# A change to a kernel

A Trainium2 kernel in raw Bass. Each change is traced through the code before it is run; then its result is given, and at the end why.

## The inputs

From the reference program:

~~~python
kernel_name = 'mk_conv_seq_d1_conv_nhwc96_23ea7d'
_drawn_inputs = setup_inputs
def setup_inputs(seed: int = 0):
    np.random.seed(seed)
    _w = jnp.asarray
    def _rec_inputs():
        import jax
        import jax.numpy as jnp
        _gk = jax.random.key(seed)
        x = -0.0002221 + 1 * jax.random.normal(jax.random.fold_in(_gk, 1), (4, 256, 256, 96), jnp.float32)
        return x
    x = _rec_inputs()
    def _L0_conv_setup():
        import jax, jax.numpy as jnp
        import numpy as np
        EMBED = 96
        HEADS = 3
        KD = EMBED // HEADS
        WIN = 8
        SHIFT = 4
        EPS = 1e-06
        def _ln(x, g, b):
            m = jnp.mean(x, axis=-1, keepdims=True)
            v = jnp.mean(jnp.square(x - m), axis=-1, keepdims=True)
            return (x - m) * jax.lax.rsqrt(v + EPS) * g + b
        key = jax.random.key(seed)
        ks = jax.random.split(key, 8)
        d = EMBED
        s = 0.02
        def rn(k, shape):
            return jax.random.normal(k, shape, jnp.float32) * s
        return {'x': jax.random.normal(ks[0], (4, 256, 256, d), jnp.float32), 'ln1_g': jnp.ones((d,), jnp.float32), 'ln1_b': jnp.zeros((d,), jnp.float32), 'wq': rn(ks[1], (d, HEADS, KD)), 'bq': jnp.zeros((HEADS, KD), jnp.float32), 'wk': rn(ks[2], (d, HEADS, KD)), 'bk': jnp.zeros((HEADS, KD), jnp.float32), 'wv': rn(ks[3], (d, HEADS, KD)), 'bv': jnp.zeros((HEADS, KD), jnp.float32), 'wo': rn(ks[4], (HEADS, KD, d)), 'bo': jnp.zeros((d,), jnp.float32), 'ln2_g': jnp.ones((d,), jnp.float32), 'ln2_b': jnp.zeros((d,), jnp.float32), 'w1': rn(ks[5], (d, 4 * d)), 'b1': jnp.zeros((4 * d,), jnp.float32), 'w2': rn(ks[6], (4 * d, d)), 'b2': jnp.zeros((d,), jnp.float32)}
    _L0_conv_all = _L0_conv_setup()
    _L0_conv_in = {k: v for k, v in _L0_conv_all.items() if k in ('ln1_g', 'ln1_b', 'wq', 'bq', 'wk', 'bk', 'wv', 'bv', 'wo', 'bo', 'ln2_g', 'ln2_b', 'w1', 'b1', 'w2', 'b2', )}
    del _L0_conv_all
    return {
        "x": x,
        "L0_conv_ln1_g": _L0_conv_in["ln1_g"],
        "L0_conv_ln1_b": _L0_conv_in["ln1_b"],
        "L0_conv_wq": _L0_conv_in["wq"],
        "L0_conv_bq": _L0_conv_in["bq"],
        "L0_conv_wk": _L0_conv_in["wk"],
        "L0_conv_bk": _L0_conv_in["bk"],
        "L0_conv_wv": _L0_conv_in["wv"],
        "L0_conv_bv": _L0_conv_in["bv"],
        "L0_conv_wo": _L0_conv_in["wo"],
        "L0_conv_bo": _L0_conv_in["bo"],
        "L0_conv_ln2_g": _L0_conv_in["ln2_g"],
        "L0_conv_ln2_b": _L0_conv_in["ln2_b"],
        "L0_conv_w1": _L0_conv_in["w1"],
        "L0_conv_b1": _L0_conv_in["b1"],
        "L0_conv_w2": _L0_conv_in["w2"],
        "L0_conv_b2": _L0_conv_in["b2"],
    }
def setup_inputs(seed=0):
    import zlib
    import numpy as np
    out = dict(_drawn_inputs(seed))
    spreads = {'L0_conv_ln1_g': (1.0, 0.6),
     'L0_conv_ln1_b': (0.0, 0.8),
     'L0_conv_bq': (0.0, 0.8),
     'L0_conv_bk': (0.0, 0.8),
     'L0_conv_bv': (0.0, 0.372),
     'L0_conv_bo': (0.0, 0.1),
     'L0_conv_ln2_g': (1.0, 0.6),
     'L0_conv_ln2_b': (0.0, 0.8),
     'L0_conv_b1': (0.0, 0.423),
     'L0_conv_b2': (0.0, 0.1)}
    factors = {'L0_conv_wq': 8.0, 'L0_conv_wk': 8.0, 'L0_conv_wv': 8.0}
    for name, (base, spread) in spreads.items():
        noise = np.random.default_rng([zlib.crc32(name.encode()), seed]).standard_normal(out[name].shape)
        drawn = base * np.exp(spread * noise) if base else spread * noise
        out[name] = jnp.asarray(drawn.astype(out[name].dtype))
    for name, factor in factors.items():
        out[name] = (out[name] * factor).astype(out[name].dtype)
    return out
~~~

## The kernel

This version passes the check below. Parts that the changes do not touch are left out, as marked.

~~~python
from contextlib import ExitStack
import concourse.bass as bass
from concourse import mybir
FP32 = mybir.dt.float32
FP32R = mybir.dt.float32r
ALU = mybir.AluOpType
ACT = mybir.ActivationFunctionType
AXIS = mybir.AxisListType
IMAGES, HEIGHT, WIDTH, C = 4, 256, 256, 96
HEADS, KD, WIN, SHIFT = 3, 32, 8, 4
F = 4 * C
FCHUNKS = F // 128
EPS = 1e-6
SCALE = KD ** -0.5
P = 128
WROWS = IMAGES * HEIGHT // WIN
UNITS = 2 * WROWS
WINDOWS = WIDTH // WIN // 2
WT = WIN * WIN
TOK = WINDOWS * WT
TILES = TOK // P
QUADS = WINDOWS // 4
BATCH = 16
BATCH_ROWS = BATCH // 2
BATCHES = UNITS // BATCH
SLOTS = 2 * BATCH
ROW = WIDTH * C
SEG = WIN * C
ONES = C
LOAD_DMAS = (2, 6)
SHARES = TOK // 2
GROUP = 4 * C
SPLIT_STEPS = ((0, 0), (1, 0), (0, 1))
PART = QUADS
def swin_block(nc, x, ln1_g, ln1_b, wq, bq, wk, bk, wv, bv, wo, bo, ln2_g, ln2_b, w1, b1, w2, b2, out):
    x_rows = x.rearrange("b (g r) w c -> (b g) r (w c)", r=SHIFT)
    out_rows = out.rearrange("b (g r) w c -> (b g) r (w c)", r=SHIFT)
    with ExitStack() as ctx:
        def sb(name, *shape, dtype=FP32):
            return ctx.enter_context(nc.sbuf_tensor(name, list(shape), dtype))
        def sb_split(name, *shape):
            return [sb(f"{name}_{half}", *shape, dtype=FP32R) for half in ("upper", "lower")]
        def sem(name):
            return ctx.enter_context(nc.semaphore(name))
        stream = sb("stream", P, SLOTS, SEG)
        normed1 = sb("normed1", P, TILES, C)
        normed2 = sb("normed2", P, TILES, C)
        hT = sb("hT", P, TOK)
        hT_split = sb_split("hT", P, TOK)
# ... lines 50 to 52 left out
        probs = sb("probs", P, 2, HEADS, 2 * PART, WT)
        probsT = sb("probsT", P, HEADS, QUADS, P)
        oT = sb("oT", P, TOK)
        h2T = sb_split("h2T", P, TOK)
        gelu = sb("gelu", P, FCHUNKS, TOK)
        qkv_raw = sb("qkv_raw", C, 3, C)
        qkv_w = sb("qkv_w", P, 3, C)
        qk_split = sb_split("qk_split", P, 2, C)
        wo_w = sb("wo_w", P, C)
        w1_raw = sb("w1_raw", C, F)
        w1_w = sb("w1_w", P, F)
        w1_split = sb_split("w1_split", P, F)
        w2_w = sb("w2_w", P, FCHUNKS, C)
        b2_all = sb("b2_all", P, C)
        ln_cols = sb("ln_cols", C, 4)
        bias_rows = sb("bias_rows", P, 3 * C + F)
        ident = sb("ident", P, P)
        eps_col = sb("eps_col", P, 1)
        stats = [sb(f"stats{i}", P, TILES, 6) for i in (1, 2)]
# ... lines 72 to 87 left out
        psum = ctx.enter_context(nc.psum_tensor("psum", [P, 8, 512], FP32))
        S_BANKS = ((0, 1, 2), (5, 6, 7))
        PT_BANKS = (3, 4, 0)
        T_BANKS = (3, 4)
        QK_BANKS = (3, 4, 2, 5)
        PV_BANKS = (0, 1)
        V_BANKS = (3, 4)
        O_BANKS = (6, 7)
        T2_BANKS = (0, 1)
        UP_BANKS = ((0, 2, 1), (3, 4, 5))
        DOWN_BANKS = (6, 7)
        weights_in = sem("weights_in")
        consts_set = sem("consts_set")
        passed = sem("passed")
        ident_zeroed = sem("ident_zeroed")
        rows_cleared = sem("rows_cleared")
        bias_folded = sem("bias_folded")
        weights_ready = sem("weights_ready")
# ... lines 106 to 109 left out
        max_step = sem("max_step")
        copy_step = sem("copy_step")
        centre_step = sem("centre_step")
        upper_step = sem("upper_step")
        split_step = sem("split_step")
        log1_step = sem("log1_step")
        log2_step = sem("log2_step")
# ... lines 117 to 137 left out
        rstd2_ready = sem("rstd2_ready")
        ln2_ready = sem("ln2_ready")
        b2_added = sem("b2_added")
        t2_done = sem("t2_done")
        h2T_copied = sem("h2T_copied")
        up_done = sem("up_done")
        gelu_done = sem("gelu_done")
        down_done = sem("down_done")
        mlp_added = sem("mlp_added")
        N_WEIGHT_DMAS = 15
        LN_STEPS = 6
        block = ctx.enter_context(nc.Block())
        def wait_apart(eng, semaphore, count):
            eng.wait_ge(semaphore, count)
            eng.sem_inc(passed, 1)
        def pieces(row, half):
# ... lines 154 to 158 left out
            for part, group in ((0, upper), (1, lower)):
# ... lines 160 to 162 left out
                else:
# ... lines 164 to 166 left out
                    yield group, 0, edge, 1, SHIFT * C, SHIFT * C
        def dram_and_sbuf(rows, row, half, slot):
            for group, col, first, n, width, at in pieces(row, half):
                dram = rows[group, :, col:col + n * width].rearrange("r (w e) -> w r e", e=width)
                yield dram, stream[first:first + 4 * n, slot, at:at + width]
        @block.sync
        def _(sp):
            for i, w in enumerate((wq, wk, wv)):
                sp.dma_start(qkv_raw[:, i, :], w.rearrange("c h d -> c (h d)")).then_inc(weights_in, 16)
            for i, b in enumerate((bq, bk, bv)):
                sp.dma_start(bias_rows[ONES:ONES + 1, i * C:(i + 1) * C],
                             b.rearrange("(a h) d -> a (h d)", a=1)).then_inc(weights_in, 16)
            sp.dma_start(bias_rows[ONES:ONES + 1, 3 * C:3 * C + F],
                         b1.rearrange("(a n) -> a n", a=1)).then_inc(weights_in, 16)
            sp.dma_start(w1_raw[:, :], w1).then_inc(weights_in, 16)
            for i, col in enumerate((ln1_g, ln1_b, ln2_g, ln2_b)):
                sp.dma_start(ln_cols[:, i:i + 1], col.rearrange("(c a) -> c a", a=1)).then_inc(weights_in, 16)
            sp.dma_start(w2_w[:, :, :], w2.rearrange("(j p) c -> p j c", p=P)).then_inc(weights_in, 16)
            sp.dma_start(b2_all[:, :], b2.partition_broadcast(P)).then_inc(weights_in, 16)
            sp.dma_start(wo_w[0:C, :], wo.rearrange("h d c -> (h d) c")).then_inc(weights_in, 16)
            def load(row, source_row, half):
                if not (isinstance(row, int) and row == 0):
                    wait_apart(sp, x_loaded[half], 16 * LOAD_DMAS[half] * row)
                slot = (2 * row + half) % SLOTS if isinstance(row, int) else (2 * row + half) & (SLOTS - 1)
                for dram, sbuf in dram_and_sbuf(x_rows, source_row, half, slot):
                    sp.dma_start(sbuf, dram).then_inc(x_loaded[half], 16)
            def store(row, half):
                wait_apart(sp, mlp_added, 2 * (2 * row + half + 1) + 1)
                slot = (2 * row + half) & (SLOTS - 1)
                for dram, sbuf in dram_and_sbuf(out_rows, row, half, slot):
                    sp.dma_start(dram, sbuf).then_inc(stored, 16)
            def store_batch(batch_row):
                with sp.Fori(0, BATCH_ROWS) as r:
                    for half in (0, 1):
                        store(batch_row + r, half)
                wait_apart(sp, stored, 16 * sum(LOAD_DMAS) * (batch_row + BATCH_ROWS))
            for half in (0, 1):
                load(0, 0, half)
            with sp.Fori(1, 2 * BATCH_ROWS) as row:
                for half in (0, 1):
                    load(row, row, half)
            with sp.Fori(0, BATCHES - 2) as b:
                store_batch(b * BATCH_ROWS)
                with sp.Fori(0, BATCH_ROWS) as r:
                    for half in (0, 1):
                        row = b * BATCH_ROWS + r + 2 * BATCH_ROWS
                        load(row, row, half)
            store_batch((BATCHES - 2) * BATCH_ROWS)
            for row, half in ((0, 0), (0, 1), (1, 0)):
                load(BATCHES * BATCH_ROWS + row, row, half)
            store_batch((BATCHES - 1) * BATCH_ROWS)
        @block.gpsimd
        def _(pool):
            nc.gpsimd.memset(ident[:, :], 0.0).then_inc(ident_zeroed, 1)
            pool.wait_ge(ident_zeroed, 1)
            nc.gpsimd.affine_select(out=ident[:, :], in_=ident[:, :], compare_op=ALU.not_equal, fill=1.0,
                                    base=0, pattern=[[-1, P]], channel_multiplier=1).then_inc(consts_set, 1)
            def normalise_probs(u, buffer):
                for h in range(HEADS):
                    if h != 1:
                        pool.wait_ge(inv_ready, 2 * u + (1 if h == 0 else 2))
                    block_h = probs[:, buffer, h, :, :]
                    inv = prob_inv[:, h, :].unsqueeze(2).to_broadcast((P, 2 * PART, WT))
                    nc.gpsimd.tensor_tensor(block_h, block_h, inv, ALU.mult).then_inc(probs_ready, 1)
            def unite_hT(u):
                pool.wait_ge(hT_copied, 2 * (u + 1))
                if not (isinstance(u, int) and u == 0):
                    pool.wait_ge(v_done, 2 * u)
                nc.gpsimd.tensor_tensor(hT[0:C, :], hT_split[0][0:C, :], hT_split[1][0:C, :], ALU.add)\
                    .then_inc(hT_united, 1)
            def normalise2(b):
                u = b * BATCH
                def per_tile(stat):
                    return stat[:, 0, :].unsqueeze(2).to_broadcast((P, TILES, C))
                pool.wait_ge(rstd2_ready, u + 1)
                nc.gpsimd.tensor_tensor(normed2[:, :, :],
                                        stream[:, u & (SLOTS - 1), :].rearrange("p (t c) -> p t c", c=C),
                                        per_tile(mean2), ALU.subtract).then_inc(centre_step, 1)
                pool.wait_ge(centre_step, b + 1)
                nc.gpsimd.tensor_tensor(normed2[:, :, :], normed2[:, :, :], per_tile(rstd2), ALU.mult)\
                    .then_inc(ln2_ready, 1)
            def add_b2(u):
                pool.wait_ge(ln2_ready, u + 1)
                now = stream[:, u & (SLOTS - 1), :].rearrange("p (t c) -> p t c", c=C)
                nc.gpsimd.tensor_tensor(now, now, b2_all[:, :].unsqueeze(1).to_broadcast((P, TILES, C)),
                                        ALU.add).then_inc(b2_added, 1)
            pool.wait_ge(weights_in, 16 * (N_WEIGHT_DMAS + 1))
            unite_hT(0)
            unite_hT(1)
            normalise_probs(0, 0)
            with pool.Fori(0, BATCHES) as b:
                batch = b * BATCH
                unite_hT(batch + 2)
                normalise_probs(batch + 1, 1)
                unite_hT(batch + 3)
                normalise2(b)
                normalise_probs(batch + 2, 0)
                with pool.Fori(1, BATCH_ROWS) as r:
                    for half in (0, 1):
                        u = batch + 2 * r + half
                        unite_hT(u + 2)
                        normalise_probs(u + 1, 1 - half)
                with pool.Fori(0, BATCH) as j:
                    add_b2(batch + j)
        @block.tensor
        def _(pe):
            pe.wait_ge(weights_in, 16 * (N_WEIGHT_DMAS + 1))
            nc.tensor.matmul(psum[ONES:ONES + 1, 0, 0:3 * C], ln_cols[:, 1:2],
                             qkv_raw[:, :, :].rearrange("c i n -> c (i n)"), start=True, stop=True)
            nc.tensor.matmul(psum[ONES:ONES + 1, 1, 0:F], ln_cols[:, 3:4], w1_raw[:, :],
                             start=True, stop=True).then_inc(bias_folded, 1)
            pe.wait_ge(weights_ready, 6)
            pe.wait_ge(consts_set, 4)
            def transpose_rows(normed, banks, g, done):
                for t in range(TILES // 2):
                    last = nc.tensor.transpose(psum[0:C, banks[g], t * P:(t + 1) * P],
                                               normed[:, g * (TILES // 2) + t, :], ident[:, :])
                last.then_inc(done, 1)
            def transpose1(u, g, steady):
                if g == 0:
                    pe.wait_ge(ln1_ready, u + 1)
                if steady:
                    pe.wait_ge(v_copied, 2 * (u - 1) + g + 1)
                transpose_rows(normed1, T_BANKS, g, t1_done)
# ... lines 291 to 303 left out
            def project_v(u):
                pe.wait_ge(hT_united, u + 1)
                for n in range(TILES):
                    if n % 4 == 0:
                        pe.wait_ge(qk_copied, 4 * u + n // 4 + 1)
                    last = nc.tensor.matmul(psum[:, V_BANKS[n // 4], (n % 4) * C:(n % 4 + 1) * C],
                                            hT[:, n * P:(n + 1) * P], qkv_w[:, 2, :],
                                            start=True, stop=True)
                    if n % 4 == 3:
                        last.then_inc(v_done, 1)
# ... lines 314 to 367 left out
            def project_qk_and_attend(u, buffer):
                project_qk(u + 2, 0, True)
                project_qk(u + 2, 1, True)
                pe.wait_ge(pt_copied, HEADS * (u + 1))
                wait_apart(pe, exp_done, 2 * HEADS * (u + 1) + 2)
                attend(0, buffer)
                attend(1, buffer)
                project_qk(u + 2, 2, True)
                attend(2, buffer)
                attend(3, buffer)
                project_qk(u + 2, 3, True)
            def project_out(u, g):
                if g == 0:
                    pe.wait_ge(oT_copied, 2 * (u + 1))
                pe.wait_ge(exp_done, 2 * HEADS * (u + 1) + 5 + g)
                for t in range(TILES // 2):
                    c = g * (TILES // 2) + t
                    last = nc.tensor.matmul(psum[:, O_BANKS[g], t * C:(t + 1) * C],
                                            oT[:, c * P:(c + 1) * P], wo_w[:, :], start=True, stop=True)
                last.then_inc(o_done, 1)
            def attention_step(u, half, first):
                score_and_transpose(u, half, first)
                project_qk_and_attend(u, half)
                project_v(u + 2)
                project_out(u, 0)
            def transpose2(u, steady):
                pe.wait_ge(ln2_ready, u + 1)
                if steady:
                    pe.wait_ge(gelu_done, 2 * FCHUNKS * u - FCHUNKS)
                for g in range(2):
                    transpose_rows(normed2, T2_BANKS, g, t2_done)
            def up(u, part, steady):
                pe.wait_ge(h2T_copied, 2 * u + 1 + part)
                if part and steady:
                    pe.wait_ge(gelu_done, 2 * FCHUNKS * u)
                for j in range(FCHUNKS):
                    if part == 0 and j == 2:
                        pe.wait_ge(h2T_copied, 2 * u + 2)
                    for step, (w, h) in enumerate(SPLIT_STEPS):
                        last = nc.tensor.matmul(psum[:, UP_BANKS[part][j], :],
                                                w1_split[w][:, j * P:(j + 1) * P],
                                                h2T[h][:, part * SHARES:(part + 1) * SHARES],
                                                start=(step == 0), stop=(step == 2))
                    last.then_inc(up_done, 1)
            def down(u, part, steady):
                pe.wait_ge(gelu_done, 2 * FCHUNKS * u + FCHUNKS * (part + 1))
                if steady:
                    pe.wait_ge(mlp_added, 2 * u + part)
                for t in range(TILES // 2):
                    c = part * (TILES // 2) + t
                    for j in range(FCHUNKS):
                        last = nc.tensor.matmul(psum[:, DOWN_BANKS[part], t * C:(t + 1) * C],
                                                gelu[:, j, c * P:(c + 1) * P], w2_w[:, j, :],
                                                start=(j == 0), stop=(j == FCHUNKS - 1))
                last.then_inc(down_done, 1)
            def mlp_step(u, first, last):
                up(u, 1, not first)
                if not last:
                    transpose2(u + 1, True)
                down(u, 0, not first)
                if not last:
                    up(u + 1, 0, True)
                down(u, 1, not first)
            for g in range(2):
                transpose1(0, g, False)
            for n in range(4):
# ... lines 434 to 444 left out
            with pe.Fori(0, BATCHES) as b:
# ... lines 446 to 449 left out
                    for half in (0, 1):
                        attention_step(batch + 2 * r + half, half, False)
                project_out(batch + BATCH - 1, 1)
                transpose2(batch, False)
                pe.wait_ge(exp_done, 2 * HEADS * (batch + BATCH + 1))
                pe.wait_ge(qk_copied, 4 * (batch + BATCH + 2))
                pe.wait_ge(v_copied, 2 * (batch + BATCH + 2))
                up(batch, 0, False)
                pe.wait_ge(attn_added, 2 * (batch + BATCH))
                mlp_step(batch, True, False)
                with pe.Fori(1, BATCH - 1) as j:
                    mlp_step(batch + j, False, False)
                mlp_step(batch + BATCH - 1, False, True)
                pe.wait_ge(gelu_done, 2 * FCHUNKS * (batch + BATCH))
        @block.scalar
        def _(act):
            def log1_of(u):
                act.wait_ge(ln1_step, LN_STEPS * (u + 1))
                nc.scalar.activation(log_var[0][:, :], sq_dev[0][:, :], ACT.Ln, bias=eps_col[:, :],
                                     scale=1.0 / C).then_inc(log1_step, 1)
            def rstd1_of(u):
                act.wait_ge(log1_step, u + 1)
                nc.scalar.activation(rstd1[:, :], log_var[0][:, :], ACT.Exp, scale=-0.5).then_inc(rstd1_ready, 1)
            def log2_of(u):
                act.wait_ge(ln2_step, LN_STEPS * (u + 1))
                nc.scalar.activation(log_var[1][:, :], sq_dev[1][:, :], ACT.Ln, bias=eps_col[:, :],
                                     scale=1.0 / C).then_inc(log2_step, 1)
            def rstd2_of(u):
                act.wait_ge(log2_step, u + 1)
                nc.scalar.activation(rstd2[:, u & (BATCH - 1), :], log_var[1][:, :], ACT.Exp, scale=-0.5)\
                    .then_inc(rstd2_ready, 1)
# ... lines 481 to 488 left out
            def copy_qk(u, n):
                act.wait_ge(qk_done, 4 * u + n + 1)
                group, which = divmod(n, 2)
                nc.scalar.activation((qT, kT)[which][:, group * SHARES:(group + 1) * SHARES],
                                     psum[0:C, QK_BANKS[n], :], ACT.Copy).then_inc(qk_copied, 1)
            def copy_probsT(u, h):
                act.wait_ge(pt_done, HEADS * u + h + 1)
                nc.scalar.activation(probsT[:, h, :, :].rearrange("p q k -> p (q k)"),
                                     psum[:, PT_BANKS[h], :], ACT.Copy).then_inc(pt_copied, 1)
            def copy_v(u, buffer):
                for g in range(2):
                    act.wait_ge(v_done, 2 * u + g + 1)
                    nc.scalar.activation(v[:, buffer, 2 * g:2 * g + 2, :, :].rearrange("p q w c -> p (q w c)"),
                                         psum[:, V_BANKS[g], 0:GROUP], ACT.Copy).then_inc(v_copied, 1)
            def exps(u, buffer, part, h):
                act.wait_ge(bias_ready, 2 * u + part + 1)
                for t in range(PART):
                    tile = PART * part + t
                    last = nc.scalar.activation(
                        probs[:, buffer, h, tile, :],
                        psum[:, S_BANKS[part][h], t * WT:(t + 1) * WT], ACT.Exp,
                        bias=exp_bias[:, h, tile:tile + 1], scale=SCALE,
                        accum_out=prob_sum[:, h, tile:tile + 1])
                last.then_inc(exp_done, 1)
            def attention_step(u, half, first):
                other = 1 - half
                copy_hT_upper(u + 2)
                act.wait_ge(inv_ready, 2 * (u + 1))
                exps(u + 1, other, 0, 0)
                copy_probsT(u, 0)
                exps(u + 1, other, 0, 1)
                copy_probsT(u, 1)
                copy_probsT(u, 2)
                if not first:
                    log2_of(u - 1)
                exps(u + 1, other, 0, 2)
                if not first:
                    rstd2_of(u - 1)
                copy_qk(u + 2, 0)
                copy_qk(u + 2, 1)
                exps(u + 1, other, 1, 0)
                exps(u + 1, other, 1, 1)
                log1_of(u + 3)
                copy_qk(u + 2, 2)
                rstd1_of(u + 3)
                copy_qk(u + 2, 3)
                exps(u + 1, other, 1, 2)
                copy_v(u + 2, half)
            def gelus(u, part):
                for j in range(FCHUNKS):
                    act.wait_ge(up_done, 2 * FCHUNKS * u + FCHUNKS * part + j + 1)
                    nc.scalar.activation(gelu[:, j, part * SHARES:(part + 1) * SHARES],
                                         psum[:, UP_BANKS[part][j], :], ACT.Gelu).then_inc(gelu_done, 1)
            act.wait_ge(rows_cleared, 5)
            act.dma_start(wo_w[ONES:ONES + 1, :], bo.rearrange("(a n) -> a n", a=1)).then_inc(weights_in, 16)
            act.wait_ge(consts_set, 4)
            nc.scalar.preload_act_table_set("natural_log_exp_and_others")
            log1_of(0)
# ... lines 547 to 562 left out
            with act.Fori(0, BATCHES) as b:
# ... lines 564 to 570 left out
                log2_of(batch + BATCH - 1)
                rstd2_of(batch + BATCH - 1)
                nc.scalar.preload_act_table_set("gelu_and_others")
                with act.Fori(0, BATCH) as j:
                    gelus(batch + j, 0)
                    gelus(batch + j, 1)
        @block.vector
        def _(dve):
            nc.vector.memset(eps_col[:, :], EPS).then_inc(consts_set, 1)
            for rows in (qkv_w[C:P, :, :], wo_w[C:P, :], w1_w[C:P, :], hT[C:P, :], oT[C:P, :]):
                nc.vector.memset(rows, 0.0).then_inc(rows_cleared, 1)
            dve.wait_ge(rows_cleared, 5)
            for t in (hT, oT):
                nc.vector.memset(t[ONES:ONES + 1, :], 1.0).then_inc(consts_set, 1)
            dve.wait_ge(weights_in, 16 * (N_WEIGHT_DMAS + 1))
            nc.vector.tensor_scalar(qkv_w[0:C, :, :].rearrange("c i n -> c (i n)"),
                                    qkv_raw[:, :, :].rearrange("c i n -> c (i n)"),
                                    ln_cols[:, 0:1], None, ALU.mult).then_inc(weights_ready, 1)
            nc.vector.tensor_scalar(w1_w[0:C, :], w1_raw[:, :], ln_cols[:, 2:3], None, ALU.mult)\
                .then_inc(weights_ready, 1)
            dve.wait_ge(bias_folded, 1)
            dve.wait_ge(consts_set, 4)
            for upper, lower in (hT_split, h2T):
                nc.vector.tensor_copy(upper[C:P, :], oT[C:P, :])
                nc.vector.tensor_tensor(lower[C:P, :], oT[C:P, :], oT[C:P, :], ALU.subtract)
            nc.vector.tensor_tensor(qkv_w[ONES:ONES + 1, :, :].rearrange("c i n -> c (i n)"),
                                    psum[ONES:ONES + 1, 0, 0:3 * C], bias_rows[ONES:ONES + 1, 0:3 * C],
                                    ALU.add).then_inc(weights_ready, 1)
            nc.vector.tensor_tensor(w1_w[ONES:ONES + 1, :], psum[ONES:ONES + 1, 1, 0:F],
                                    bias_rows[ONES:ONES + 1, 3 * C:3 * C + F], ALU.add)\
                .then_inc(weights_ready, 1)
            dve.wait_ge(weights_ready, 4)
            split = ((w1_w[:, :], [half[:, :] for half in w1_split]),
                     (qkv_w[:, 0:2, :], [half[:, :, :] for half in qk_split]))
            for whole, (upper, lower) in split:
                nc.vector.tensor_copy(upper, whole).then_inc(split_step, 1)
            dve.wait_ge(split_step, 2)
            for whole, (upper, lower) in split:
                nc.vector.tensor_tensor(lower, whole, upper, ALU.subtract).then_inc(weights_ready, 1)
            def slot_of(u):
                return u % SLOTS if isinstance(u, int) else u & (SLOTS - 1)
            def statistics(u, i, step, mean):
                at = LN_STEPS * u
                slot = slot_of(u)
# ... lines 615 to 630 left out
            def normalise(u, normed, mean, inv, ready):
                slot = slot_of(u)
                for c in range(TILES):
                    last = nc.vector.tensor_scalar(normed[:, c, :], stream[:, slot, c * C:(c + 1) * C],
                                                   mean[:, c:c + 1], inv[:, c:c + 1],
                                                   ALU.subtract, ALU.mult)
                last.then_inc(ready, 1)
            def statistics1(u, row, half):
                wait_apart(dve, x_loaded[half], 16 * LOAD_DMAS[half] * (row + 1))
                statistics(u, 0, ln1_step, mean1[:, :])
            def normalise1(u):
                dve.wait_ge(rstd1_ready, u + 1)
                normalise(u, normed1, mean1, rstd1, ln1_ready)
# ... lines 644 to 663 left out
            def invert_sums(u, first, last, steady):
                dve.wait_ge(exp_done, 2 * HEADS * u + HEADS + last)
                if steady and first == 0:
                    dve.wait_ge(probs_ready, HEADS * u)
                nc.vector.reciprocal(
                    prob_inv[:, first:last, :].rearrange("p h t -> p (h t)"),
                    prob_sum[:, first:last, :].rearrange("p h t -> p (h t)")).then_inc(inv_ready, 1)
# ... lines 671 to 678 left out
            def add_into_stream(u, banks, g, added):
                part = stream[:, slot_of(u), g * GROUP:(g + 1) * GROUP]
                nc.vector.tensor_tensor(part, part, psum[:, banks[g], 0:GROUP], ALU.add).then_inc(added, 1)
            def add_attention(u, g):
                dve.wait_ge(o_done, 2 * u + g + 1)
                add_into_stream(u, O_BANKS, g, attn_added)
            def statistics2(u):
                wait_apart(dve, attn_added, 2 * (u + 1))
                statistics(u, 1, ln2_step, mean2[:, u & (BATCH - 1), :])
            def normalise2(b, j):
                u = b * BATCH + j
                dve.wait_ge(rstd2_ready, u + 1)
                nc.vector.tensor_copy(mean2_now[:, :], mean2[:, u & (BATCH - 1), :]).then_inc(copy_step, 1)
                nc.vector.tensor_copy(rstd2_now[:, :], rstd2[:, u & (BATCH - 1), :]).then_inc(copy_step, 1)
                dve.wait_ge(copy_step, 2 * ((BATCH - 1) * b + j))
                normalise(u, normed2, mean2_now, rstd2_now, ln2_ready)
            def copy_h2T(u):
                tokens = [slice(g * SHARES, (g + 1) * SHARES) for g in range(2)]
                for g in range(2):
                    dve.wait_ge(t2_done, 2 * u + g + 1)
                    nc.vector.tensor_copy(h2T[0][0:C, tokens[g]], psum[0:C, T2_BANKS[g], :])\
                        .then_inc(upper_step, 1)
                for g in range(2):
                    dve.wait_ge(upper_step, 2 * u + g + 1)
                    nc.vector.tensor_tensor(h2T[1][0:C, tokens[g]], psum[0:C, T2_BANKS[g], :],
                                            h2T[0][0:C, tokens[g]], ALU.subtract).then_inc(h2T_copied, 1)
            def add_mlp(u):
                dve.wait_ge(b2_added, u + 1)
                for g in range(2):
                    dve.wait_ge(down_done, 2 * u + g + 1)
                    add_into_stream(u, DOWN_BANKS, g, mlp_added)
            dve.sem_inc(mlp_added, 1)
# ... lines 711 to 724 left out
            def attention_step(row, half, first):
                u = 2 * row + half
                if not first:
                    add_attention(u - 1, 1)
                maxima(u + 1, 0)
                copy_hT_lower(u + 2, 0)
                copy_hT_lower(u + 2, 1)
                if not first:
                    statistics2(u - 1)
                maxima(u + 1, 1)
                statistics1(u + 3, row + 1 + half, 1 - half)
                copy_oT(u)
                invert_sums(u + 1, 0, 2, True)
                normalise1(u + 3)
                invert_sums(u + 1, 2, 3, True)
                add_attention(u, 0)
            with dve.Fori(0, BATCHES) as b:
# ... lines 742 to 746 left out
                    for half in (0, 1):
                        attention_step(batch_row + r, half, False)
                add_attention(batch + BATCH - 1, 1)
                copy_h2T(batch)
                statistics2(batch + BATCH - 1)
                normalise2(b, 1)
                with dve.Fori(0, BATCH - 2) as j:
                    copy_h2T(batch + j + 1)
                    normalise2(b, j + 2)
                    add_mlp(batch + j)
                copy_h2T(batch + BATCH - 1)
                add_mlp(batch + BATCH - 2)
                add_mlp(batch + BATCH - 1)
_INS = ["x", "L0_conv_ln1_g", "L0_conv_ln1_b", "L0_conv_wq", "L0_conv_bq", "L0_conv_wk", "L0_conv_bk",
        "L0_conv_wv", "L0_conv_bv", "L0_conv_wo", "L0_conv_bo", "L0_conv_ln2_g", "L0_conv_ln2_b",
        "L0_conv_w1", "L0_conv_b1", "L0_conv_w2", "L0_conv_b2"]
def kernel(**inputs):
# ... lines 764 to 768 left out
    for name in _INS:
        a = np.ascontiguousarray(inputs[name])
        arrays[f"in_{name}"] = a
        args.append(nc.dram_tensor(f"in_{name}", a.shape, mybir.dt.from_np(a.dtype), kind="ExternalInput").ap())
    out = nc.dram_tensor("out", (IMAGES, HEIGHT, WIDTH, C), FP32, kind="ExternalOutput").ap()
# ... lines 774 to 777 left out
~~~

## The check

Each version is built for the chip and then run in the instruction-level simulator with its race detector on. The run must end, and the outputs must be finite and agree with the reference within bounds. A version can fail by a data race, a semaphore race, a deadlock, NaN or inf, wrong values, a read of memory that it has not written, or a refusal by the build. The simulator fills memory that was never written with NaN and refuses most reads of bytes that still belong to an earlier tile. The race detector takes semaphore waits and drains, with what follows from them, as order. Queue order serves between TensorE's matmuls and transposes, except in the row-tile case below; on another engine it does not order a compute instruction's write after an earlier compute instruction's read, whatever the distance. It also counts as data races, when nothing orders them, two engines on one PSUM bank and 32-partition quadrant, reads included; two matmuls from different row tiles of one tiling mode into one bank and quadrant; and two Pool instructions in which different Q7 cores both read or both write the same 16 partitions, the cores being counted from each operand's start partition. A wait on an engine's compute instruction covers its earlier compute instructions. Most reads of SBUF or PSUM bytes last written under another tensor's name are refused, padding included.

## Change 1, to the kernel above

~~~diff
--- before.py
+++ after.py
@@ -30,6 +30,10 @@
 LOAD_DMAS = (2, 6)
 SHARES = TOK // 2
 GROUP = 4 * C
+CB = 32
+CBLOCKS = C // CB
+CORNERS = P // CB
+CORNER_TOK = TOK // CORNERS
 SPLIT_STEPS = ((0, 0), (1, 0), (0, 1))
 PART = QUADS
 def swin_block(nc, x, ln1_g, ln1_b, wq, bq, wk, bk, wv, bv, wo, bo, ln2_g, ln2_b, w1, b1, w2, b2, out):
@@ -53,19 +57,24 @@
         probs = sb("probs", P, 2, HEADS, 2 * PART, WT)
         probsT = sb("probsT", P, HEADS, QUADS, P)
         oT = sb("oT", P, TOK)
-        h2T = sb_split("h2T", P, TOK)
-        gelu = sb("gelu", P, FCHUNKS, TOK)
-        qkv_raw = sb("qkv_raw", C, 3, C)
+        h2_turned = sb("h2_turned", P, TILES, CBLOCKS, CB)
+        h2 = [sb_split(f"h2_{i}", P, TILES, CBLOCKS, CB) for i in range(2)]
+        gelu = [sb(f"gelu{i}", P, FCHUNKS, TILES, CORNERS, CB) for i in range(2)]
+        startup = gelu[1][:, :, :, :, :].rearrange("p j t a r -> p (j t a r)")
+        w1_w = startup[:, 0:CBLOCKS * F].rearrange("p (b f) -> p b f", f=F)
+        qkv_raw = startup[0:C, CBLOCKS * F:CBLOCKS * F + 3 * C].rearrange("c (i n) -> c i n", n=C)
         qkv_w = sb("qkv_w", P, 3, C)
         qk_split = sb_split("qk_split", P, 2, C)
         wo_w = sb("wo_w", P, C)
-        w1_raw = sb("w1_raw", C, F)
-        w1_w = sb("w1_w", P, F)
-        w1_split = sb_split("w1_split", P, F)
+        w1_split = sb_split("w1_split", P, CBLOCKS, F)
+        ln2_gain = sb("ln2_gain", P, CBLOCKS)
+        ln2_shift = sb("ln2_shift", CB, CBLOCKS)
+        b1_col = sb("b1_col", P, FCHUNKS)
+        up_bias = sb("up_bias", P, FCHUNKS)
         w2_w = sb("w2_w", P, FCHUNKS, C)
         b2_all = sb("b2_all", P, C)
-        ln_cols = sb("ln_cols", C, 4)
-        bias_rows = sb("bias_rows", P, 3 * C + F)
+        ln_cols = sb("ln_cols", C, 2)
+        bias_rows = sb("bias_rows", P, 3 * C)
         ident = sb("ident", P, P)
         eps_col = sb("eps_col", P, 1)
         stats = [sb(f"stats{i}", P, TILES, 6) for i in (1, 2)]
@@ -93,8 +102,7 @@
         PV_BANKS = (0, 1)
         V_BANKS = (3, 4)
         O_BANKS = (6, 7)
-        T2_BANKS = (0, 1)
-        UP_BANKS = ((0, 2, 1), (3, 4, 5))
+        UP_SLOTS = 2
         DOWN_BANKS = (6, 7)
         weights_in = sem("weights_in")
         consts_set = sem("consts_set")
@@ -110,7 +118,6 @@
         max_step = sem("max_step")
         copy_step = sem("copy_step")
         centre_step = sem("centre_step")
-        upper_step = sem("upper_step")
         split_step = sem("split_step")
         log1_step = sem("log1_step")
         log2_step = sem("log2_step")
@@ -138,13 +145,14 @@
         rstd2_ready = sem("rstd2_ready")
         ln2_ready = sem("ln2_ready")
         b2_added = sem("b2_added")
-        t2_done = sem("t2_done")
-        h2T_copied = sem("h2T_copied")
+        h2_turn_done = sem("h2_turn_done")
+        h2_upper_ready = sem("h2_upper_ready")
+        h2_ready = sem("h2_ready")
         up_done = sem("up_done")
         gelu_done = sem("gelu_done")
         down_done = sem("down_done")
         mlp_added = sem("mlp_added")
-        N_WEIGHT_DMAS = 15
+        N_WEIGHT_DMAS = 21
         LN_STEPS = 6
         block = ctx.enter_context(nc.Block())
         def wait_apart(eng, semaphore, count):
@@ -176,10 +184,16 @@
             for i, b in enumerate((bq, bk, bv)):
                 sp.dma_start(bias_rows[ONES:ONES + 1, i * C:(i + 1) * C],
                              b.rearrange("(a h) d -> a (h d)", a=1)).then_inc(weights_in, 16)
-            sp.dma_start(bias_rows[ONES:ONES + 1, 3 * C:3 * C + F],
-                         b1.rearrange("(a n) -> a n", a=1)).then_inc(weights_in, 16)
-            sp.dma_start(w1_raw[:, :], w1).then_inc(weights_in, 16)
-            for i, col in enumerate((ln1_g, ln1_b, ln2_g, ln2_b)):
+            for a in range(CORNERS):
+                rows = slice(CB * a, CB * (a + 1))
+                sp.dma_start(w1_w[rows, :, :], w1.rearrange("(b c) f -> c b f", c=CB)).then_inc(weights_in, 16)
+                sp.dma_start(ln2_gain[rows, :], ln2_g.rearrange("(b c) -> c b", c=CB),
+                             allow_slow_non_contiguous=True).then_inc(weights_in, 16)
+            sp.dma_start(ln2_shift[:, :], ln2_b.rearrange("(b c) -> c b", c=CB),
+                         allow_slow_non_contiguous=True).then_inc(weights_in, 16)
+            sp.dma_start(b1_col[:, :], b1.rearrange("(j p) -> p j", p=P),
+                         allow_slow_non_contiguous=True).then_inc(weights_in, 16)
+            for i, col in enumerate((ln1_g, ln1_b)):
                 sp.dma_start(ln_cols[:, i:i + 1], col.rearrange("(c a) -> c a", a=1)).then_inc(weights_in, 16)
             sp.dma_start(w2_w[:, :, :], w2.rearrange("(j p) c -> p j c", p=P)).then_inc(weights_in, 16)
             sp.dma_start(b2_all[:, :], b2.partition_broadcast(P)).then_inc(weights_in, 16)
@@ -273,8 +287,11 @@
             pe.wait_ge(weights_in, 16 * (N_WEIGHT_DMAS + 1))
             nc.tensor.matmul(psum[ONES:ONES + 1, 0, 0:3 * C], ln_cols[:, 1:2],
                              qkv_raw[:, :, :].rearrange("c i n -> c (i n)"), start=True, stop=True)
-            nc.tensor.matmul(psum[ONES:ONES + 1, 1, 0:F], ln_cols[:, 3:4], w1_raw[:, :],
-                             start=True, stop=True).then_inc(bias_folded, 1)
+            for j in range(FCHUNKS):
+                for b in range(CBLOCKS):
+                    folded = nc.tensor.matmul(psum[:, 1, j:j + 1], w1_w[0:CB, b, j * P:(j + 1) * P],
+                                              ln2_shift[:, b:b + 1], start=(b == 0), stop=(b == CBLOCKS - 1))
+            folded.then_inc(bias_folded, 1)
             pe.wait_ge(weights_ready, 6)
             pe.wait_ge(consts_set, 4)
             def transpose_rows(normed, banks, g, done):
@@ -390,44 +407,38 @@
                 project_qk_and_attend(u, half)
                 project_v(u + 2)
                 project_out(u, 0)
-            def transpose2(u, steady):
-                pe.wait_ge(ln2_ready, u + 1)
-                if steady:
-                    pe.wait_ge(gelu_done, 2 * FCHUNKS * u - FCHUNKS)
-                for g in range(2):
-                    transpose_rows(normed2, T2_BANKS, g, t2_done)
-            def up(u, part, steady):
-                pe.wait_ge(h2T_copied, 2 * u + 1 + part)
-                if part and steady:
-                    pe.wait_ge(gelu_done, 2 * FCHUNKS * u)
-                for j in range(FCHUNKS):
-                    if part == 0 and j == 2:
-                        pe.wait_ge(h2T_copied, 2 * u + 2)
+            def up(u, odd, j, free):
+                if j == 0:
+                    pe.wait_ge(h2_ready, u + 1)
+                if free:
+                    pe.wait_ge(gelu_done, FCHUNKS * u + j + 1 - UP_SLOTS)
+                slot = (FCHUNKS * odd + j) % UP_SLOTS
+                for b in range(CBLOCKS):
                     for step, (w, h) in enumerate(SPLIT_STEPS):
-                        last = nc.tensor.matmul(psum[:, UP_BANKS[part][j], :],
-                                                w1_split[w][:, j * P:(j + 1) * P],
-                                                h2T[h][:, part * SHARES:(part + 1) * SHARES],
-                                                start=(step == 0), stop=(step == 2))
-                    last.then_inc(up_done, 1)
-            def down(u, part, steady):
-                pe.wait_ge(gelu_done, 2 * FCHUNKS * u + FCHUNKS * (part + 1))
+                        for a in range(CORNERS):
+                            rows = slice(CB * a, CB * (a + 1))
+                            last = nc.tensor.matmul(
+                                psum[:, a, slot * CORNER_TOK:(slot + 1) * CORNER_TOK],
+                                w1_split[w][rows, b, j * P:(j + 1) * P], h2[odd][h][rows, :, b, :],
+                                start=(b == 0 and step == 0), stop=(b == CBLOCKS - 1 and step == 2))
+                last.then_inc(up_done, 1)
+            def down(u, odd, part, steady):
+                pe.wait_ge(gelu_done, FCHUNKS * (u + 1))
                 if steady:
                     pe.wait_ge(mlp_added, 2 * u + part)
                 for t in range(TILES // 2):
-                    c = part * (TILES // 2) + t
                     for j in range(FCHUNKS):
                         last = nc.tensor.matmul(psum[:, DOWN_BANKS[part], t * C:(t + 1) * C],
-                                                gelu[:, j, c * P:(c + 1) * P], w2_w[:, j, :],
-                                                start=(j == 0), stop=(j == FCHUNKS - 1))
+                                                gelu[odd][:, j, part * (TILES // 2) + t, :, :]
+                                                .rearrange("p a r -> p (a r)"),
+                                                w2_w[:, j, :], start=(j == 0), stop=(j == FCHUNKS - 1))
                 last.then_inc(down_done, 1)
-            def mlp_step(u, first, last):
-                up(u, 1, not first)
-                if not last:
-                    transpose2(u + 1, True)
-                down(u, 0, not first)
-                if not last:
-                    up(u + 1, 0, True)
-                down(u, 1, not first)
+            def mlp_step(u, odd, first):
+                up(u + 1, 1 - odd, 0, True)
+                up(u + 1, 1 - odd, 1, True)
+                down(u, odd, 0, not first)
+                up(u + 1, 1 - odd, 2, True)
+                down(u, odd, 1, not first)
             for g in range(2):
                 transpose1(0, g, False)
             for n in range(4):
@@ -450,17 +461,20 @@
                     for half in (0, 1):
                         attention_step(batch + 2 * r + half, half, False)
                 project_out(batch + BATCH - 1, 1)
-                transpose2(batch, False)
                 pe.wait_ge(exp_done, 2 * HEADS * (batch + BATCH + 1))
                 pe.wait_ge(qk_copied, 4 * (batch + BATCH + 2))
                 pe.wait_ge(v_copied, 2 * (batch + BATCH + 2))
-                up(batch, 0, False)
+                up(batch, 0, 0, False)
+                up(batch, 0, 1, False)
+                up(batch, 0, 2, True)
                 pe.wait_ge(attn_added, 2 * (batch + BATCH))
-                mlp_step(batch, True, False)
-                with pe.Fori(1, BATCH - 1) as j:
-                    mlp_step(batch + j, False, False)
-                mlp_step(batch + BATCH - 1, False, True)
-                pe.wait_ge(gelu_done, 2 * FCHUNKS * (batch + BATCH))
+                mlp_step(batch, 0, True)
+                with pe.Fori(0, BATCH // 2 - 1) as k:
+                    mlp_step(batch + 2 * k + 1, 1, False)
+                    mlp_step(batch + 2 * k + 2, 0, False)
+                for part in range(2):
+                    down(batch + BATCH - 1, 1, part, True)
+                pe.wait_ge(gelu_done, FCHUNKS * (batch + BATCH))
         @block.scalar
         def _(act):
             def log1_of(u):
@@ -534,12 +548,17 @@
                 copy_qk(u + 2, 3)
                 exps(u + 1, other, 1, 2)
                 copy_v(u + 2, half)
-            def gelus(u, part):
+            def gelus(u, odd, steady):
                 for j in range(FCHUNKS):
-                    act.wait_ge(up_done, 2 * FCHUNKS * u + FCHUNKS * part + j + 1)
-                    nc.scalar.activation(gelu[:, j, part * SHARES:(part + 1) * SHARES],
-                                         psum[:, UP_BANKS[part][j], :], ACT.Gelu).then_inc(gelu_done, 1)
-            act.wait_ge(rows_cleared, 5)
+                    act.wait_ge(up_done, FCHUNKS * u + j + 1)
+                    if steady and j == 0:
+                        act.wait_ge(down_done, 2 * (u - 1))
+                    slot = (FCHUNKS * odd + j) % UP_SLOTS
+                    nc.scalar.activation(gelu[odd][:, j, :, :, :].rearrange("p t a r -> p a t r"),
+                                         psum[:, 0:CORNERS, slot * CORNER_TOK:(slot + 1) * CORNER_TOK]
+                                         .rearrange("p a (t r) -> p a t r", r=CB),
+                                         ACT.Gelu, bias=up_bias[:, j:j + 1]).then_inc(gelu_done, 1)
+            act.wait_ge(rows_cleared, 4)
             act.dma_start(wo_w[ONES:ONES + 1, :], bo.rearrange("(a n) -> a n", a=1)).then_inc(weights_in, 16)
             act.wait_ge(consts_set, 4)
             nc.scalar.preload_act_table_set("natural_log_exp_and_others")
@@ -571,36 +590,38 @@
                 log2_of(batch + BATCH - 1)
                 rstd2_of(batch + BATCH - 1)
                 nc.scalar.preload_act_table_set("gelu_and_others")
-                with act.Fori(0, BATCH) as j:
-                    gelus(batch + j, 0)
-                    gelus(batch + j, 1)
+                for odd in range(2):
+                    gelus(batch + odd, odd, False)
+                with act.Fori(1, BATCH // 2) as k:
+                    for odd in range(2):
+                        gelus(batch + 2 * k + odd, odd, True)
         @block.vector
         def _(dve):
             nc.vector.memset(eps_col[:, :], EPS).then_inc(consts_set, 1)
-            for rows in (qkv_w[C:P, :, :], wo_w[C:P, :], w1_w[C:P, :], hT[C:P, :], oT[C:P, :]):
+            for rows in (qkv_w[C:P, :, :], wo_w[C:P, :], hT[C:P, :], oT[C:P, :]):
                 nc.vector.memset(rows, 0.0).then_inc(rows_cleared, 1)
-            dve.wait_ge(rows_cleared, 5)
+            dve.wait_ge(rows_cleared, 4)
             for t in (hT, oT):
                 nc.vector.memset(t[ONES:ONES + 1, :], 1.0).then_inc(consts_set, 1)
             dve.wait_ge(weights_in, 16 * (N_WEIGHT_DMAS + 1))
             nc.vector.tensor_scalar(qkv_w[0:C, :, :].rearrange("c i n -> c (i n)"),
                                     qkv_raw[:, :, :].rearrange("c i n -> c (i n)"),
                                     ln_cols[:, 0:1], None, ALU.mult).then_inc(weights_ready, 1)
-            nc.vector.tensor_scalar(w1_w[0:C, :], w1_raw[:, :], ln_cols[:, 2:3], None, ALU.mult)\
-                .then_inc(weights_ready, 1)
             dve.wait_ge(bias_folded, 1)
+            for b in range(CBLOCKS):
+                scaled = nc.vector.tensor_scalar(w1_w[:, b, :], w1_w[:, b, :], ln2_gain[:, b:b + 1], None,
+                                                 ALU.mult)
+            scaled.then_inc(weights_ready, 1)
             dve.wait_ge(consts_set, 4)
-            for upper, lower in (hT_split, h2T):
-                nc.vector.tensor_copy(upper[C:P, :], oT[C:P, :])
-                nc.vector.tensor_tensor(lower[C:P, :], oT[C:P, :], oT[C:P, :], ALU.subtract)
+            nc.vector.tensor_copy(hT_split[0][C:P, :], oT[C:P, :])
+            nc.vector.tensor_tensor(hT_split[1][C:P, :], oT[C:P, :], oT[C:P, :], ALU.subtract)
             nc.vector.tensor_tensor(qkv_w[ONES:ONES + 1, :, :].rearrange("c i n -> c (i n)"),
                                     psum[ONES:ONES + 1, 0, 0:3 * C], bias_rows[ONES:ONES + 1, 0:3 * C],
                                     ALU.add).then_inc(weights_ready, 1)
-            nc.vector.tensor_tensor(w1_w[ONES:ONES + 1, :], psum[ONES:ONES + 1, 1, 0:F],
-                                    bias_rows[ONES:ONES + 1, 3 * C:3 * C + F], ALU.add)\
+            nc.vector.tensor_tensor(up_bias[:, :], psum[:, 1, 0:FCHUNKS], b1_col[:, :], ALU.add)\
                 .then_inc(weights_ready, 1)
             dve.wait_ge(weights_ready, 4)
-            split = ((w1_w[:, :], [half[:, :] for half in w1_split]),
+            split = ((w1_w[:, :, :], [half[:, :, :] for half in w1_split]),
                      (qkv_w[:, 0:2, :], [half[:, :, :] for half in qk_split]))
             for whole, (upper, lower) in split:
                 nc.vector.tensor_copy(upper, whole).then_inc(split_step, 1)
@@ -692,16 +713,18 @@
                 nc.vector.tensor_copy(rstd2_now[:, :], rstd2[:, u & (BATCH - 1), :]).then_inc(copy_step, 1)
                 dve.wait_ge(copy_step, 2 * ((BATCH - 1) * b + j))
                 normalise(u, normed2, mean2_now, rstd2_now, ln2_ready)
-            def copy_h2T(u):
-                tokens = [slice(g * SHARES, (g + 1) * SHARES) for g in range(2)]
-                for g in range(2):
-                    dve.wait_ge(t2_done, 2 * u + g + 1)
-                    nc.vector.tensor_copy(h2T[0][0:C, tokens[g]], psum[0:C, T2_BANKS[g], :])\
-                        .then_inc(upper_step, 1)
-                for g in range(2):
-                    dve.wait_ge(upper_step, 2 * u + g + 1)
-                    nc.vector.tensor_tensor(h2T[1][0:C, tokens[g]], psum[0:C, T2_BANKS[g], :],
-                                            h2T[0][0:C, tokens[g]], ALU.subtract).then_inc(h2T_copied, 1)
+            def turn_h2(u):
+                dve.wait_ge(ln2_ready, u + 1)
+                nc.vector.transpose(h2_turned[:, :, :, :].rearrange("p t b r -> p (t b r)"),
+                                    normed2[:, :, :].rearrange("p t c -> p (t c)")).then_inc(h2_turn_done, 1)
+            def split_h2(u, odd, steady):
+                if steady:
+                    dve.wait_ge(up_done, FCHUNKS * (u - 1))
+                dve.wait_ge(h2_turn_done, u + 1)
+                nc.vector.tensor_copy(h2[odd][0][:, :, :, :], h2_turned[:, :, :, :]).then_inc(h2_upper_ready, 1)
+                dve.wait_ge(h2_upper_ready, u + 1)
+                nc.vector.tensor_tensor(h2[odd][1][:, :, :, :], h2_turned[:, :, :, :], h2[odd][0][:, :, :, :],
+                                        ALU.subtract).then_inc(h2_ready, 1)
             def add_mlp(u):
                 dve.wait_ge(b2_added, u + 1)
                 for g in range(2):
@@ -747,14 +770,27 @@
                     for half in (0, 1):
                         attention_step(batch_row + r, half, False)
                 add_attention(batch + BATCH - 1, 1)
-                copy_h2T(batch)
+                turn_h2(batch)
+                split_h2(batch, 0, False)
                 statistics2(batch + BATCH - 1)
                 normalise2(b, 1)
-                with dve.Fori(0, BATCH - 2) as j:
-                    copy_h2T(batch + j + 1)
-                    normalise2(b, j + 2)
-                    add_mlp(batch + j)
-                copy_h2T(batch + BATCH - 1)
+                turn_h2(batch + 1)
+                split_h2(batch + 1, 1, False)
+                normalise2(b, 2)
+                add_mlp(batch)
+                with dve.Fori(0, BATCH // 2 - 2) as k:
+                    for odd in range(2):
+                        j = 2 * k + 2 + odd
+                        turn_h2(batch + j)
+                        split_h2(batch + j, odd, True)
+                        normalise2(b, j + 1)
+                        add_mlp(batch + j - 1)
+                turn_h2(batch + BATCH - 2)
+                split_h2(batch + BATCH - 2, 0, True)
+                normalise2(b, BATCH - 1)
+                add_mlp(batch + BATCH - 3)
+                turn_h2(batch + BATCH - 1)
+                split_h2(batch + BATCH - 1, 1, True)
                 add_mlp(batch + BATCH - 2)
                 add_mlp(batch + BATCH - 1)
 _INS = ["x", "L0_conv_ln1_g", "L0_conv_ln1_b", "L0_conv_wq", "L0_conv_bq", "L0_conv_wk", "L0_conv_bk",
~~~

### Trace

1. The diff, hunk by hunk.
 - Constants: `CB=32`, `CBLOCKS=3`, `CORNERS=4`, `CORNER_TOK=256`.
 - Buffers: `h2T` goes. `h2_turned`, two `h2` pairs and two `gelu` buffers come. `w1_w` and `qkv_raw` become views of `gelu[1]`. `w1_split` becomes [128,3,384]. Added are `ln2_gain`, `ln2_shift`, `b1_col` and `up_bias`.
 - Banks: `T2_BANKS` and `UP_BANKS` go; `UP_SLOTS=2` comes.
 - Semaphores: `h2_turn_done`, `h2_upper_ready` and `h2_ready` replace `t2_done`, `upper_step` and `h2T_copied`. `N_WEIGHT_DMAS` is 21.
 - SP: new weight DMAs.
 - PE: fold of `ln2_b` into bank 1; new `up`, `down`, `mlp_step`; new batch tail.
 - ACT: `gelus` reads four banks at once, with a bias.
 - DVE: four row memsets, `w1_w` scaled in place, `up_bias`, `turn_h2`, `split_h2`, new batch loop.

2. Weight DMA count. SP issues 3 + 3 + 4·2 + 1 + 1 + 2 + 1 + 1 + 1 = 21, and ACT issues one for `bo`. Waits are for 16·22, so they agree. `rows_cleared` has 4 increments and both waits are for 4. `weights_ready`: qkv scale, w1 scale, qkv bias, `up_bias`, two splits = 6, as PE waits.

3. Does the aliasing of `gelu[1]` lose startup data? One partition holds 3·8·4·32 = 3072 floats; `w1_w` takes 0..1151 and `qkv_raw` 1152..1439. Both are views of one tensor, so the name is the same. The in-place scale of `w1_w` follows `dve.wait_ge(bias_folded, 1)`, after PE's reads. DVE's last read of it is the subtract that increments `weights_ready`; PE waits for 6 before any `up`, and ACT's first `gelu[1]` write waits on `up_done`. Closed by that chain.

4. SBUF space in bytes per partition. `stream` 98304, `normed1/2` 6144, `hT` 4096, `hT_split` 8192, `probs` 12288, `probsT` 6144, `oT` 4096, `h2_turned` 3072, `h2` 12288, `gelu` 24576, `qkv_w` 1152, `qk_split` 3072 as 2·2·96·4 each, which is 2·768 = 1536 in all. With 1536 the printed sum is 181888. `wo_w` 384, `w1_split` 9216, `w2_w` 1152, `b2_all` 384, `bias_rows` 1152, `ident` 512, stats 384 bring 195072. The declarations of `qT`, `kT`, `v` and the small columns are left out; full-size guesses of about 14 KiB and 2 KiB would leave the total near but below about 208 KiB. The exact total cannot be formed, so no finding rests on it.

5. Layout. The Vector engine transposes independent 32×32 blocks. Block (a, t, b) gives `h2_turned[32a+c, t, b, r] = normed2[32a+r, t, 32b+c]`. The `up` matmul contracts c in rows 32a..32a+31 and puts tokens (t, r) of corner a in bank a. `gelus` writes p a t r into the [j, t, a, r] layout, and `down` reads `(a r)` as the token partition 0..127. The values line up. The three b blocks and three split steps form one accumulation of 9 matmuls.

6. Row tiles. Could two row tiles meet in one bank? Tile a always writes `psum[:, a, ...]`, so tile 0 has bank 0 and tile 3 has bank 3. Different tiles of `up` never share one. The startup fold uses rows 0..31 only, in bank 1.

7. Zero region. Slot 0 is columns 0..255 and slot 1 columns 256..511 of each bank. `start` clears the bits of the whole bank, but only one group is open per bank at a time: 9 matmuls of slot 0 end before slot 1's first. Data of the finished slot stays. Sums are safe.

8. Now the two slots against the reader. With n = 3u + j, the wait is `pe.wait_ge(gelu_done, FCHUNKS * u + j + 1 - UP_SLOTS)`, that is gelu_done ≥ n − 1. This covers Gelus 0..n−2. Is Gelu n−1 also complete before PE writes group n?
 - First trip, batch 0: `up(batch, 0, 0, False)` fills slot 0 in banks 0..3 and raises `up_done` to 1. ACT passes `act.wait_ge(up_done, 1)` and reads `psum[:, 0:CORNERS, 0:256]`. PE goes straight to `up(batch, 0, 1, False)`, with no `gelu_done` wait, and writes columns 256..511 of banks 0..3.
 - Next: `up(batch, 0, 2, True)` waits for gelu_done ≥ 1 and writes slot 0, while Gelu 1 reads slot 1.
 - Middle, u=5, odd=1, j=1: n=16, slot (3+1)%2 = 0; wait ≥ 15. Gelu 15 (index from 0), slot 1, may be in progress.
 - Last, u=15, j=2: n=47, wait ≥ 46, covering Gelus 0..45; Gelu 46 stays unordered.
 Byte ranges are disjoint, but the bank and quadrants are the same: a 2 KiB bank holds 512 floats and both slots lie in it. The Trainium skill's PSUM page says a TensorE write beside a ScalarE read on one bank × quadrant collides even at disjoint columns, so guarding must be by bank × quadrant.

9. Could some other wait order them? For group n = 1 against Gelu 0, PE's preceding waits are `h2_ready`, `exp_done`, `qk_copied`, `v_copied`; all concern earlier work, and Gelu 0 itself follows `up_done` from group 0. In the reverse direction Gelu 0 waits only for group 0. Nothing orders the pair. In steady state `down(u, ...)` waits for gelu_done ≥ 3(u+1), but it sits between groups 1 and 2 of unit u+1, so it does not cover Gelu of group 3(u+1)+1 before group 3(u+1)+2. The old code gave concurrently live chunks whole banks of their own, so this sharing is new.

10. DVE hazards. `turn_h2(batch)` reads `normed2`; the wait on `h2_turn_done` in `split_h2` precedes the `normed2` rewrite. `h2_turned` is rewritten after `turn_h2` waits for `ln2_ready`, incremented by a DVE instruction later than the previous split, so its reads are covered. `split_h2(u)` waits for up_done ≥ 3(u−1), so PE has finished with unit u−2, the last user of that `h2` pair.

11. Deadlock. `gelus` at u waits for down_done ≥ 2(u−1), meaning units to u−2. PE's `down(u−2)` needs only Gelus to 3(u−1). Except for each batch's first unit, `down(u, part)` needs mlp_added ≥ 2u+part, and the initial extra 1 makes that the add of the same part of unit u−1. DVE reaches `add_mlp(batch)` after splitting `batch+1`, which waits for no `up_done`. Progress holds to the final `gelu_done` wait of 3·(batch+16).

12. Forecast. Startup, layout, accumulation and counts appear sound. The fault is the slot pair inside one bank: TensorE writes one half while ScalarE may read the other, in all four quadrants of banks 0 to 3, ordered by no semaphore on any trip. The first pair is group 1 against Gelu 0 of batch 0. The race detector is expected to report a PSUM bank conflict. The left-out helpers do not lie between those two accesses. The unformed space total is the only rival.

Verdict before the run: it fails with a data race (chance of passing: 5 in 100).

### Result

The version failed with a data race.

~~~text
PsumBankConflict: PSUM bank conflict (core 0): Activation READ(psum) and the earlier PE WRITE(psum) both use PSUM bank 0, partitions 0-31, and nothing orders them: the earlier instruction is PE instruction #2483 and engine Activation is only synchronized with PE instructions through #2454.
Prior Instruction I-1996 :  PE Matmult out=[dt.float32@psum_set+256:[[4096, 128], [1, 256]]] in=[dt.float32r@h2_0_upper_set+64:[[768, 32], [96, 8], [1, 32]], dt.float32r@w1_split_lower_set+896:[[1152, 32], [1, 128]]] start_tensor_calc=False stop_tensor_calc=False tile_size=(32, 128) tile_position=(0, 0) 
Current Instruction I-3051 : ACT Activation wait:S[up_done]>=R[Activation_tmp_2656] out=[dt.float32@gelu0_set:[[3072, 128], [32, 4], [128, 8], [1, 32]]] in=[dt.float32@psum_set:[[4096, 128], [512, 4], [1, 256]], dt.float32@up_bias_set:[[3, 128], [1, 1]], 1, 0] func=ActivationFunctionType.Gelu  update:S[gelu_done]++1
~~~

## Trying a fix

Step 8 found this fault. The prior PE matmul, `psum_set+256` with weights at +896, is b=2, j=1 in slot 1; the Activation instruction is Gelu 0 on slot 0. PE #2483 is beyond #2454. A repair must complete each Gelu before the next group: `UP_SLOTS = 1`, and a wait at j=1.

~~~diff
--- before.py
+++ after.py
@@ -103,5 +103,5 @@
         V_BANKS = (3, 4)
         O_BANKS = (6, 7)
-        UP_SLOTS = 2
+        UP_SLOTS = 1
         DOWN_BANKS = (6, 7)
         weights_in = sem("weights_in")
@@ -466,5 +466,5 @@
                 pe.wait_ge(v_copied, 2 * (batch + BATCH + 2))
                 up(batch, 0, 0, False)
-                up(batch, 0, 1, False)
+                up(batch, 0, 1, True)
                 up(batch, 0, 2, True)
                 pe.wait_ge(attn_added, 2 * (batch + BATCH))
~~~

Every group n after a batch's first now waits for gelu_done ≥ n, and the batch's first follows the final gelu_done wait, so no Gelu shares banks 0 to 3 with a PE write. The new wait cannot close a cycle: Gelu j=0 of unit u+1 needs down_done ≥ 2u, whose downs precede `up(u + 1, ...)` in PE order. Space is unchanged. A hidden fault in the transpose layout or a left-out attention line remains the risk. Chance of passing: 85 in 100.

The patched version passed the check.

The run confirms that ordering each Gelu before the next group cures the fault; the patched version was not run on a chip. It gives up the slot alternation and the overlap of an `up` group with the Gelu before it; `down` can still overlap. The two edits were not tested apart. "A repair must" is too wide: completing each Gelu before the next group is one cure, for groups that all use banks 0 to 3. "the batch's first follows the final gelu_done wait" is false for batch 0, which has no earlier Gelu. "Gelu j=0 of unit u+1 needs down_done ≥ 2u" does not hold for the first two units of each batch, where `steady` is False and that wait is absent, so the new wait closes no cycle there either.

## Why change 1 failed

The Trainium skill's PSUM page gives the rule: TensorE and ScalarE may not both be on one bank and 32-partition quadrant unordered, even at disjoint columns.

Before the change each chunk of a part had its own bank in `UP_BANKS`, and the `gelu_done` waits in `transpose2` and `up` covered the Gelus that read a bank before its rewrite.

A chip would be harmed where the accesses overlap: `PSUM_COLLISION`, status 1004, mostly wrong data for the reader (not run).

The trace in hindsight. Step 8 decided it. Recounted, its waits of 15 for n=16 and 46 for n=47 hold.

Step 10 is false in "incremented by a DVE instruction later than the previous split": for the first unit of each batch, Pool's `normalise2(b)` increments `ln2_ready`. Order still holds, through `rstd2_ready`, `log2_step` and the later DVE `ln2_step`.

Step 4 first gives "`qk_split` 3072"; the right value, 1536, follows there and is in the sum. It leans on guessed sizes for buffers whose declarations are left out. The result settles that doubt: the build fitted.

Step 10 also says that `split_h2(u)` waits for `up_done` ≥ 3(u−1), and step 11 that `gelus` at u waits for `down_done` ≥ 2(u−1). For the first two units of each batch `steady` is False and neither wait is there. Order still holds: DVE's `add_mlp` of the previous batch waited for `down_done`, which covers PE's earlier `up` matmuls, and ACT's `up_done` wait covers PE's earlier `down` matmuls.

The trace named no second fault, and the pass of the patched version shows none behind the first.

To carry over. When a change packs two double-buffer slots into one PSUM bank, count the producer's wait against the consumer's newest read of that bank and quadrant, not of the slot's columns.
